# Reordered partition blocks for the node and adjacency loads, x1 traffic shared by two DMA queues, and a transposed path for the negated left logits

A Trainium2 kernel in raw Bass, reviewed for correctness before it was run.

## The reference

~~~python
import numpy as np
import jax
import jax.numpy as jnp
def _softmax(x, axis=-1):
    return jax.nn.softmax(x, axis=axis)
def _gelu(x):
    return jax.nn.gelu(x, approximate=True)
def _silu(x):
    return jax.nn.silu(x)
def _sigmoid(x):
    return jax.nn.sigmoid(x)
def _layernorm(x, axis=-1, eps=1e-05):
    m = jnp.mean(x, axis=axis, keepdims=True)
    v = jnp.var(x, axis=axis, keepdims=True)
    return (x - m) / jnp.sqrt(v + eps)
def _scatter_add(tgt, idx, src, axis=0):
    return tgt.at[idx].add(src)
def _segment_sum(src, seg, n):
    return jax.ops.segment_sum(src, seg, n)
kernel_name = 'mk_adj_preln_d2_adj_r2_5f3689'
def setup_inputs(seed: int=0):
    np.random.seed(seed)
    _w = jnp.asarray
    def _rec_inputs():
        import jax
        import jax.numpy as jnp
        _gk = jax.random.key(seed)
        x = -2.603e-05 + 0.05003 * jax.random.normal(jax.random.fold_in(_gk, 1), (4096, 128), jnp.float32)
        _w = (1.0 + jnp.arange(4096, dtype=jnp.float32)) ** (-0.5)
        _w = _w / _w.mean()
        _pij = jnp.clip(0.00390625 * _w[:, None] * _w[None, :], 0.0, 1.0)
        _a = jax.random.uniform(jax.random.fold_in(_gk, 2), (4096, 4096)) < _pij
        _a = jnp.logical_or(_a, jnp.eye(4096, dtype=bool))
        _af = _a.astype(jnp.float32)
        _af = _af / jnp.maximum(_af.sum(-1, keepdims=True), 1.0)
        adj = _af
        return (x, adj)
    x, adj = _rec_inputs()
    def _L0_gnn_setup():
        import jax, jax.numpy as jnp
        import numpy as np
        MIN_NORM = 1e-15
        BALL_EPS = 1e-05
        C_IN = 1.0
        C_OUT = 1.0
        def _artanh(x):
            x = jnp.clip(x, -1.0 + 1e-07, 1.0 - 1e-07)
            return 0.5 * (jnp.log1p(x) - jnp.log1p(-x))
        def _norm(x):
            return jnp.maximum(jnp.linalg.norm(x, axis=-1, keepdims=True), MIN_NORM)
        def proj(x, c):
            norm = _norm(x)
            maxnorm = (1.0 - BALL_EPS) / jnp.sqrt(c)
            return jnp.where(norm > maxnorm, x / norm * maxnorm, x)
        def expmap0(u, c):
            sc = jnp.sqrt(c)
            un = _norm(u)
            return jnp.tanh(sc * un) * u / (sc * un)
        def logmap0(p, c):
            sc = jnp.sqrt(c)
            pn = _norm(p)
            return _artanh(sc * pn) * p / (sc * pn)
        def mobius_matvec(m, x, c):
            sc = jnp.sqrt(c)
            xn = _norm(x)
            mx = x @ m.T
            mxn = _norm(mx)
            res = jnp.tanh(mxn / xn * _artanh(sc * xn)) * mx / (mxn * sc)
            zero_row = jnp.all(mx == 0, axis=-1, keepdims=True)
            return jnp.where(zero_row, jnp.zeros((), dtype=res.dtype), res)
        def mobius_add(x, y, c):
            x2 = jnp.sum(x * x, axis=-1, keepdims=True)
            y2 = jnp.sum(y * y, axis=-1, keepdims=True)
            xy = jnp.sum(x * y, axis=-1, keepdims=True)
            num = (1.0 + 2.0 * c * xy + c * y2) * x + (1.0 - c * x2) * y
            denom = 1.0 + 2.0 * c * xy + c * c * x2 * y2
            return num / jnp.maximum(denom, MIN_NORM)
        key = jax.random.key(seed)
        k1, k2, k3, k4 = jax.random.split(key, 4)
        N, D_IN, D_OUT = (4096, 128, 128)
        x = proj(0.05 * jax.random.normal(k1, (N, D_IN), dtype=jnp.float32), C_IN)
        adj = jax.random.uniform(k2, (N, N), dtype=jnp.float32)
        adj = adj / jnp.sum(adj, axis=1, keepdims=True)
        bound = np.sqrt(2.0) * np.sqrt(6.0 / (D_IN + D_OUT))
        weight = jax.random.uniform(k3, (D_OUT, D_IN), dtype=jnp.float32, minval=-bound, maxval=bound)
        bias = 0.01 * jax.random.normal(k4, (D_OUT,), dtype=jnp.float32)
        return {'x': x, 'adj': adj, 'weight': weight, 'bias': bias}
    _L0_gnn_all = _L0_gnn_setup()
    _L0_gnn_in = {k: v for k, v in _L0_gnn_all.items() if k in ('weight', 'bias')}
    del _L0_gnn_all
    def _L1_gnn_setup():
        import jax, jax.numpy as jnp
        import numpy as np
        N = 4096
        IN_DIM = 256
        HID = 128
        REL_DIM = 128
        key = jax.random.key(seed)
        ks = jax.random.split(key, 8)
        s = 1.0 / np.sqrt(IN_DIM)
        return {'relation': jax.random.normal(ks[0], (N, REL_DIM), dtype=jnp.float32), 'context': jax.random.normal(ks[1], (N, IN_DIM), dtype=jnp.float32), 'adj_tensor': jax.random.randint(ks[2], (N, N), 0, 2).astype(jnp.float32), 'W_common': jax.random.normal(ks[3], (HID, IN_DIM), dtype=jnp.float32) * s, 'w_left': jax.random.normal(ks[4], (HID,), dtype=jnp.float32) * (1.0 / np.sqrt(HID)), 'b_left': jax.random.normal(ks[5], (), dtype=jnp.float32) * 0.01, 'w_right': jax.random.normal(ks[6], (HID,), dtype=jnp.float32) * (1.0 / np.sqrt(HID)), 'b_right': jax.random.normal(ks[7], (), dtype=jnp.float32) * 0.01}
    _L1_gnn_all = _L1_gnn_setup()
    _L1_gnn_in = {k: v for k, v in _L1_gnn_all.items() if k in ('context', 'W_common', 'w_left', 'b_left', 'w_right', 'b_right')}
    del _L1_gnn_all
    return {'x': x, 'adj': adj, 'L0_gnn_weight': _L0_gnn_in['weight'], 'L0_gnn_bias': _L0_gnn_in['bias'], 'L1_gnn_context': _L1_gnn_in['context'], 'L1_gnn_W_common': _L1_gnn_in['W_common'], 'L1_gnn_w_left': _L1_gnn_in['w_left'], 'L1_gnn_b_left': _L1_gnn_in['b_left'], 'L1_gnn_w_right': _L1_gnn_in['w_right'], 'L1_gnn_b_right': _L1_gnn_in['b_right']}
def reference(x, adj, L0_gnn_weight, L0_gnn_bias, L1_gnn_context, L1_gnn_W_common, L1_gnn_w_left, L1_gnn_b_left, L1_gnn_w_right, L1_gnn_b_right):
    import jax
    import jax.numpy as jnp
    def _L0_gnn_ref(x, adj, weight, bias):
        import jax, jax.numpy as jnp
        import numpy as np
        MIN_NORM = 1e-15
        BALL_EPS = 1e-05
        C_IN = 1.0
        C_OUT = 1.0
        def _artanh(x):
            x = jnp.clip(x, -1.0 + 1e-07, 1.0 - 1e-07)
            return 0.5 * (jnp.log1p(x) - jnp.log1p(-x))
        def _norm(x):
            return jnp.maximum(jnp.linalg.norm(x, axis=-1, keepdims=True), MIN_NORM)
        def proj(x, c):
            norm = _norm(x)
            maxnorm = (1.0 - BALL_EPS) / jnp.sqrt(c)
            return jnp.where(norm > maxnorm, x / norm * maxnorm, x)
        def expmap0(u, c):
            sc = jnp.sqrt(c)
            un = _norm(u)
            return jnp.tanh(sc * un) * u / (sc * un)
        def logmap0(p, c):
            sc = jnp.sqrt(c)
            pn = _norm(p)
            return _artanh(sc * pn) * p / (sc * pn)
        def mobius_matvec(m, x, c):
            sc = jnp.sqrt(c)
            xn = _norm(x)
            mx = x @ m.T
            mxn = _norm(mx)
            res = jnp.tanh(mxn / xn * _artanh(sc * xn)) * mx / (mxn * sc)
            zero_row = jnp.all(mx == 0, axis=-1, keepdims=True)
            return jnp.where(zero_row, jnp.zeros((), dtype=res.dtype), res)
        def mobius_add(x, y, c):
            x2 = jnp.sum(x * x, axis=-1, keepdims=True)
            y2 = jnp.sum(y * y, axis=-1, keepdims=True)
            xy = jnp.sum(x * y, axis=-1, keepdims=True)
            num = (1.0 + 2.0 * c * xy + c * y2) * x + (1.0 - c * x2) * y
            denom = 1.0 + 2.0 * c * xy + c * c * x2 * y2
            return num / jnp.maximum(denom, MIN_NORM)
        h = proj(mobius_matvec(weight, x, C_IN), C_IN)
        hyp_bias = proj(expmap0(bias[None, :], C_IN), C_IN)
        h = proj(mobius_add(h, hyp_bias, C_IN), C_IN)
        x_tangent = logmap0(h, C_IN)
        support_t = adj @ x_tangent
        h = proj(expmap0(support_t, C_IN), C_IN)
        xt = jax.nn.relu(logmap0(h, C_IN))
        return proj(expmap0(xt, C_OUT), C_OUT)
    def _L1_gnn_ref(relation, context, adj_tensor, W_common, w_left, b_left, w_right, b_right):
        import jax, jax.numpy as jnp
        import numpy as np
        N = 4096
        IN_DIM = 256
        HID = 128
        REL_DIM = 128
        in_fts = context @ W_common.T
        left = in_fts @ w_left + b_left
        right = in_fts @ w_right + b_right
        logits = left[:, None] + right[None, :]
        logits = jnp.where(logits >= 0, logits, 0.2 * logits)
        logits = jnp.where(adj_tensor <= 0.0, -jnp.inf, logits)
        coefs = jax.nn.softmax(logits, axis=-1)
        x = coefs @ relation
        return jax.nn.relu(x)
    h = jnp.maximum(_layernorm(x, axis=-1), 0.0)
    x = x + _L0_gnn_ref(h, adj, L0_gnn_weight, L0_gnn_bias)
    h = jnp.maximum(_layernorm(x, axis=-1), 0.0)
    x = x + _L1_gnn_ref(h, L1_gnn_context, adj, L1_gnn_W_common, L1_gnn_w_left, L1_gnn_b_left, L1_gnn_w_right, L1_gnn_b_right)
    return x
_drawn_inputs = setup_inputs
def setup_inputs(seed=0):
    import zlib
    import numpy as np
    out = dict(_drawn_inputs(seed))
    spreads = {}
    factors = {}
    for name, (base, spread) in spreads.items():
        noise = np.random.default_rng([zlib.crc32(name.encode()), seed]).standard_normal(out[name].shape)
        drawn = base * np.exp(spread * noise) if base else spread * noise
        out[name] = jnp.asarray(drawn.astype(out[name].dtype))
    for name, factor in factors.items():
        out[name] = (out[name] * factor).astype(out[name].dtype)
    return out
~~~

## The kernel before

This version passed the check below.

Parts that the change does not touch are left out, as marked.

~~~python
import math
from contextlib import ExitStack
import concourse.bass as bass
from concourse import mybir
F32 = mybir.dt.float32
F16 = mybir.dt.float16
BF16 = mybir.dt.bfloat16
I8 = mybir.dt.int8
ALU = mybir.AluOpType
ACT = mybir.ActivationFunctionType
AX_X = mybir.AxisListType.X
RMAX = bass.bass_isa.ReduceOp.max
P = 128
Q = 32
NQ = P // Q
L = 4
CH = L * P
XSLOTS = 4
HB = 2
HALVES = L // HB
TSLOTS = 4
XT_AHEAD = 4
BESIDE = 8
LOW, HIGH = range(NQ // 2), range(NQ // 2, NQ)
MIN_NORM2 = 1e-30
MAX_NORM = 1.0 - 1e-5
ARTANH_RIM = 6.103033822758835
ARTANH_CLIP = 1.0 - 1e-7
LN_EPS = 1e-5
SLOPE = 0.2
SCALE = 4096.0
class Steps:
    def __init__(self, eng, sem, base=0):
        self.eng, self.sem, self.base, self.n = eng, sem, base, 0
    def __call__(self, ins):
        self.n += 1
        ins.then_inc(self.sem, 1)
        self.eng.wait_ge(self.sem, self.base + self.n)
def bass_two_graph_layers(nc, x, adj, weight, bias, context, w_common, w_left, b_left, w_right, b_right, out):
    N, D = x.shape
    C = context.shape[1]
    NK = N // P
    NC = N // CH
    TH = NC * HALVES
    GW = 2 * D + 2
    assert D == P and NC % 2 == 0 and NC >= 4 and w_common.shape == (P, C)
    with ExitStack() as ctx:
        def sb(name, shape, dt):
            return ctx.enter_context(nc.sbuf_tensor(name, shape, dt))
        def sem(name):
            return ctx.enter_context(nc.semaphore(name))
        mask = sb("mask", [P, NC, NK, CH], I8)
        h2_room = sb("h2_room", [P, NK * D * 4], I8)
        XT_BYTES = NK * D * 4
# ... lines 55 to 92 left out
        G = [None, None]
# ... lines 94 to 120 left out
        w_wide, Wc = tmp([2, P]), tmp([C])
        x_in, h, mx = tmp([NK, D]), tmp([NK, D]), tmp([NK, D + 1])
        W_in, WT, b_colv, hb_colv = tmp([D]), tmp([D + 1]), tmp([1]), tmp([1])
        bias_b, hb, b_sq = tmp([D]), tmp([D]), tmp([D])
# ... lines 125 to 129 left out
        last_part = NK // BESIDE - 1
        first_products, products = products_in(x_in), products_in(cx[:, last_part * BESIDE:, :])
        spare_at = (NC - 2) * L * D * 4
        def late(shape):
            nonlocal spare_at
            at = spare_at
            spare_at += math.prod(shape) * 4
            assert spare_at <= NK * D * 4
            return view(h2_room, at, shape, F32)
        v_rows, lr, extreme, neg_l = late([2, C]), late([2, NK]), late([2]), late([NK])
        wlr, top_row = late([4]), late([P])
        ps = ctx.enter_context(nc.psum_tensor("ps", [P, 8, 512], F32))
        acc = [ps[:, 0, :], ps[:, 1, :]]
        support, sq1, sq2 = (ps[:, n, :].rearrange("p (l d) -> p l d", l=L) for n in (5, 6, 7))
        ps_hT = [ps[:, 0, :], ps[:, 1, :]]
        ps_mx = [ps[:, n:n + 2, 0:2 * (D + 1)].rearrange("p n (a d) -> p n a d", a=2) for n in (2, 6)]
        ps_v, ps_W = ps[:, 4, :], ps[:, 5, 0:P + 1]
        nl_dram = nc.dram_tensor("neg_left", (NK, P), F32, kind="Internal").ap()
        top_dram = nc.dram_tensor("top_right", (P, 1), F32, kind="Internal").ap()
        weights_in, context_weights_in = sem("weights_in"), sem("context_weights_in")
        x_in_sem, cx_in = [sem(f"x_loaded_{l}") for l in range(L)], [sem(f"context_loaded_{l}") for l in range(L)]
        zeroed, ident_made, powers_made = sem("ident_zeroed"), sem("ident_made"), sem("powers_made")
        adj_in = [sem(f"adj_loaded_{s}") for s in range(XSLOTS)]
        block_turned, block_multiplied, half_signed = sem("block_turned"), sem("block_multiplied"), sem("half_signed")
        dve_step, pool_step, weight_heads, weights_summed = (sem("dve_step"), sem("pool_step"), sem("weight_heads"),
                                                            sem("weights_summed"))
# ... lines 156 to 159 left out
                                                          sem("h_ready"))
        hT_turned, hT_copied, h_squared = sem("hT_turned"), sem("hT_copied"), sem("h_squared")
        mx_done, mx_squared, mx_copied = sem("mx_done"), sem("mx_squared"), sem("mx_copied")
        roots_asked, roots_done = sem("roots_asked"), sem("roots_done")
        act_asked, act_done = sem("act_asked"), sem("act_done")
        tangent_scales, fb_ready, xt_ready = sem("tangent_scales"), sem("fb_ready"), sem("xt_ready")
        v_made, v_copied = sem("v_made"), sem("v_copied")
        beside_step, nl_stored, factors_ready = sem("beside_step"), sem("nl_stored"), sem("factors_ready")
        r_ready, top_ready = sem("r_ready"), sem("top_ready")
        top_stored, top_loaded = sem("top_stored"), sem("top_loaded")
        exponents_ready, exponentials_done = sem("exponents_ready"), sem("exponentials_done")
        post_step = sem("post_step")
        support_copied, support_turned = sem("support_copied"), sem("support_turned")
        relu_ready, u_squared, relu_squared = sem("relu_ready"), sem("u_squared"), sem("relu_squared")
        sums_ready, norms_ready = sem("sums_ready"), sem("norms_ready")
        shrunk_ready, tanh_ready = sem("shrunk_ready"), sem("tanh_ready")
        xk_loaded, x1_ready, x1_stored = sem("xk_loaded"), sem("x1_ready"), sem("x1_stored")
        var_ready, norm2_ready, h2_ready = sem("var_ready"), sem("norm2_ready"), sem("h2_ready")
        nl_loaded = [sem("nl_loaded_even"), sem("nl_loaded_odd")]
        weight_cols = sem("weight_cols")
# ... lines 180 to 185 left out
        y_relu, rest0_scaled, head0_ready = sem("y_relu"), sem("rest0_scaled"), sem("head0_ready")
        x1_loaded, y_ready, out_stored = sem("x1_loaded"), sem("y_ready"), sem("out_stored")
        def nodes(t):
            return t.rearrange("(s b l q) d -> s b q l d", b=NQ, l=L, q=Q)
        x_n, out_n = nodes(x), nodes(out)
        x_l, cx_l = (t.rearrange("(s b l q) d -> l b q s d", b=NQ, l=L, q=Q) for t in (x, context))
        adj_n = adj.rearrange("(s r p) (g b j) -> s g b p r j", r=CH // Q, p=Q, b=NQ, j=L * Q)
        def pick(view_, c):
            if isinstance(c, int):
                return view_[c]
            v = view_[bass.ds(c, 1)]
            names = "abdefg"[:len(v.shape) - 1]
            return v.rearrange(f"z {' '.join(names)} -> (z {names[0]}) {' '.join(names[1:])}")
        def chunked(eng, chunk):
            chunk(0, 0)
            chunk(1, 1)
# ... lines 202 to 206 left out
        def nl_count(c, parity):
            if isinstance(c, int):
                return 16 * (c // 2 + 1)
            return c * 8 + (8 if parity else 16)
        def slot(c, g):
            return g % 3 if isinstance(c, int) and c == 0 else (3, 4, 0, 1)[g % 4]
        def compared_by_dve(c, g):
            return L if isinstance(c, int) and c == 0 and g == 0 else HB
        def by_l(t, l, j=None):
            v = t.rearrange("p (s l) d -> p l s d", l=L)[:, l]
            return v if j is None else v[:, j * L:(j + 1) * L]
        def cols_l(t, l, j=None):
            v = t.rearrange("p (s l) -> p l s", l=L)[:, l]
            return v if j is None else v[:, j * L:(j + 1) * L]
        groups = [(u // 2, u % 2, [L * s + u // 2 for s in range(L * (u % 2), L * (u % 2) + L)])
                  for u in range(NK // L)]
        NG = len(groups)
        assert NK // L // 2 == L
        block = ctx.enter_context(nc.Block())
        @block.sync
        def _(sp):
            def load_nodes(t, src, into, blocks):
                for l in range(L):
                    for b in blocks:
                        sp.dma_start(by_l(t, l)[b * Q:(b + 1) * Q], src[l, b]).then_inc(into[l], 16)
            load_nodes(x_in, x_l, x_in_sem, LOW)
            def store_x1(p):
                sp.wait_ge(x1_ready, p + 1)
                os = pick(out_n, p)
                for b in range(NQ):
                    sp.dma_start(os[b], xk[b * Q:(b + 1) * Q]).then_inc(x1_stored, 16)
            def load_x(p):
                if not (isinstance(p, int) and p == 0):
                    sp.wait_ge(x1_stored, p * (16 * NQ))
                    sp.wait_ge(h2_ready, p)
                xs = pick(x_n, p)
                for b in range(NQ):
                    sp.dma_start(xk[b * Q:(b + 1) * Q], xs[b]).then_inc(xk_loaded, 16)
            def load(c, _):
                rows = pick(adj_n, c)
                for g in range(NC):
                    if not (isinstance(c, int) and c == 0 and g < XSLOTS):
                        sp.wait_ge(block_turned, c * NK + L * (g - XSLOTS + 1))
                    first_tiles = isinstance(c, int) and c == 0 and g < XSLOTS
                    for b in (0, 2, 1, 3) if first_tiles else LOW:
                        sp.dma_start(loaded[b * Q:(b + 1) * Q, g % XSLOTS], rows[g, b]).then_inc(
                            adj_in[g % XSLOTS], 16)
                    if isinstance(c, int) and c == 0 and g == XSLOTS - 1:
                        load_nodes(cx, cx_l, cx_in, range(NQ))
                    if g == 4 and not (isinstance(c, int) and c < 2):
                        store_x1(c - 2)
                    if g == 6 and not (isinstance(c, int) and c < 1):
                        load_x(c - 1)
            def neg_left_row(c, parity):
                sp.dma_start(nl[parity], (nl_dram[c * L:(c + 1) * L] if isinstance(c, int) else
                                          nl_dram[bass.ds(c * L, L)]).rearrange("(a l) p -> a (l p)", a=1)
                             .broadcast_to([P, CH])).then_inc(nl_loaded[parity], 16)
            chunked(sp, load)
            sp.wait_ge(nl_stored, 16)
            sp.wait_ge(block_turned, NC * NK - (XSLOTS - 1) * L)
            neg_left_row(0, 0)
            store_x1(NC - 2)
            load_x(NC - 1)
            def rows_out(p):
                os = pick(out_n, p)
                for b in range(NQ):
                    sp.dma_start(x1k[b * Q:(b + 1) * Q], os[b]).then_inc(x1_loaded, 16)
                sp.wait_ge(y_ready, p + 1)
                for b in range(NQ):
                    sp.dma_start(os[b], y[b * Q:(b + 1) * Q]).then_inc(out_stored, 16)
            def chunk_of_phase_2(c, parity):
                sp.wait_ge(parts_ready, c * NC - NC)
                neg_left_row(c, parity)
                rows_out(c - 2)
            store_x1(NC - 1)
            neg_left_row(1, 1)
            sp.wait_ge(x1_stored, NC * 16 * NQ)
            sp.wait_ge(rest_ready, NK)
            sp.wait_ge(rest0_ready, NC)
            with sp.Fori(1, NC // 2) as pair:
                chunk_of_phase_2(pair * 2, 0)
                chunk_of_phase_2(pair * 2 + 1, 1)
            rows_out(NC - 2)
            for b in range(NQ):
                sp.dma_start(x1k[b * Q:(b + 1) * Q], out_n[NC - 1, b]).then_inc(x1_loaded, 16)
            for l in range(0, L, 2):
                sp.wait_ge(y_ready, NC + l // 2)
                for b in range(NQ):
                    sp.dma_start(out_n[NC - 1, b][:, l:l + 2], y[b * Q:(b + 1) * Q, l:l + 2]).then_inc(out_stored, 16)
            sp.wait_ge(out_stored, (NC + 1) * 16 * NQ)
        @block.gpsimd
        def _(pool):
            for n, value in enumerate((SLOPE, SCALE, 0.0)):
                nc.gpsimd.memset(constants[:, n:n + 1], value)
            nc.gpsimd.memset(powers[:, 0:L], -0.5)
            nc.gpsimd.memset(powers[:, L:2 * L], 0.5).then_inc(powers_made, 1)
            nc.gpsimd.memset(ident[:], 0.0).then_inc(zeroed, 1)
            pool.wait_ge(zeroed, 1)
# ... lines 305 to 307 left out
            for n, w in enumerate((w_left, w_right)):
                pool.dma_start(wlr[:, n:n + 1], w.rearrange("(d a) -> d a", a=1)).then_inc(context_weights_in, 16)
            for n, w in enumerate((b_left, b_right)):
                pool.dma_start(wlr[:, 2 + n:3 + n], w.broadcast_to([P, 1])).then_inc(context_weights_in, 16)
            pool.wait_ge(powers_made, 1)
            inv_root, root = (powers[:, n:n + 1] for n in (0, L))
            def power(dst, src, exponent):
                n = src.shape[1]
                return nc.gpsimd.tensor_tensor(dst, src, exponent.broadcast_to([P, n]), ALU.pow)
            def square_h(u):
                l, j, ks = groups[u]
                pool.wait_ge(h_ready, L * (u + 1))
                nc.gpsimd.tensor_tensor(by_l(x_in, l, j), by_l(h, l, j), by_l(h, l, j), ALU.mult).then_inc(h_squared, 1)
            for l in range(L):
                pool.wait_ge(var0_ready, l + 1)
# ... lines 323 to 329 left out
            for u in range(NG + 1):
                if L - 2 <= u < NG:
                    square_h(u)
                if u >= 2 and u % 2 == 0:
# ... lines 334 to 336 left out
                    got = by_l(mx, l, j)[:, :, 0:D]
                    nc.gpsimd.tensor_tensor(by_l(h, l, j), got, got, ALU.mult).then_inc(mx_squared, 1)
            pool.wait_ge(context_weights_in, 16 * 5)
            nc.gpsimd.tensor_copy(w_wide, wlr[:, 0:2].unsqueeze(2).broadcast_to([P, 2, P])).then_inc(w_widened, 1)
            side, tt = Steps(pool, beside_step), nc.gpsimd.tensor_tensor
            def product_of(w, part):
                ks = slice(part * BESIDE, (part + 1) * BESIDE)
                room_of = first_products if part == last_part else products
                side(tt(room_of, cx[:, ks, :], v_rows[:, w, :].unsqueeze(1).broadcast_to([P, BESIDE, C]), ALU.mult))
            def sum_of(w, part):
                ks = slice(part * BESIDE, (part + 1) * BESIDE)
                room_of = first_products if part == last_part else products
                n = C // 2
                while n:
                    dst = room_of[:, :, 0:n] if n > 1 else lr[:, w, ks].unsqueeze(2)
                    side(tt(dst, room_of[:, :, 0:n], room_of[:, :, n:2 * n], ALU.add))
                    n //= 2
            def sums_and_rows():
                tt(r_col[:], lr[:, 1, :], wlr[:, 3:4].broadcast_to([P, NK]), ALU.add).then_inc(r_ready, 1)
                side(tt(lr[:, 0, :], lr[:, 0, :], wlr[:, 2:3].broadcast_to([P, NK]), ALU.add))
                side(tt(neg_l, constants[:, 2:3].broadcast_to([P, NK]), lr[:, 0, :], ALU.subtract))
                pool.dma_start(nl_dram.rearrange("k p -> p k"), neg_l, allow_slow_non_contiguous=True).then_inc(
                    nl_stored, 16)
            def store_largest():
                pool.wait_ge(top_ready, 1)
                pool.dma_start(top_dram, extreme[:, 0:1]).then_inc(top_stored, 16)
            def everyones_largest():
                pool.wait_ge(top_stored, 16)
                pool.dma_start(top_row, top_dram.rearrange("p a -> a p").broadcast_to([P, P])).then_inc(top_loaded, 16)
            def exponents():
                pool.wait_ge(top_ready, 2)
                R = extreme[:, 1:2].broadcast_to([P, NK])
                pool.wait_ge(nl_stored, 16)
                side(tt(a_col, lr[:, 0, :], R, ALU.add))
                side(tt(s1_col, r_col[:], R, ALU.subtract))
                side(tt(b_col, a_col, constants[:, 0:1].broadcast_to([P, NK]), ALU.mult))
                side(tt(s0_col, s1_col, constants[:, 0:1].broadcast_to([P, NK]), ALU.mult))
                nc.gpsimd.tensor_scalar(lr[:, 0, :], a_col, 0.0, None, ALU.max)
                side(nc.gpsimd.tensor_scalar(neg_l, a_col, 0.0, SLOPE, ALU.min, ALU.mult))
                side(tt(lr[:, 0, :], lr[:, 0, :], neg_l, ALU.add))
                tt(a_col, a_col, lr[:, 0, :], ALU.subtract).then_inc(exponents_ready, 1)
                tt(b_col, b_col, lr[:, 0, :], ALU.subtract).then_inc(exponents_ready, 1)
            def scaled_weights():
                pool.wait_ge(exponentials_done, 1)
                two = factors[:, 2:4, :].rearrange("p a k -> p (a k)")
                tt(two, two, constants[:, 1:2].broadcast_to([P, 2 * NK]), ALU.mult).then_inc(factors_ready, 1)
            part_order = [last_part] + list(range(last_part))
            turns = [(w, part) for part in part_order for w in range(2)]
            def beside(n):
                w, part = turns[n // 2] if n < 2 * len(turns) else (None, None)
                if part is not None:
                    product_of(w, part) if n % 2 == 0 else sum_of(w, part)
                elif n == 2 * len(turns):
# ... lines 390 to 396 left out
            def shrink(p):
                UI, RN, F, VN = (post[:, a:a + L] for a in (8, 12, 20, 24))
# ... lines 399 to 401 left out
                chain(nc.gpsimd.tensor_scalar(F, UI, ARTANH_RIM, 1.0, ALU.mult, ALU.min))
                tt(VN, F, RN, ALU.mult).then_inc(shrunk_ready, 1)
                chain(tt(post[:, 16:20], post[:, 4:8], powers[:, 0:L], ALU.pow))
            def residual(p):
                INV, TH_, TF, CO = (post[:, a:a + L] for a in (16, 28, 32, 56))
# ... lines 407 to 410 left out
                chain(tt(relu_u[:], relu_u[:], CO.unsqueeze(2).broadcast_to([P, L, D]), ALU.mult))
                pool.wait_ge(xk_loaded, p * (16 * NQ) + 16 * NQ)
                tt(xk[:], relu_u[:], xk[:], ALU.add).then_inc(x1_ready, 1)
            def affine(p):
                pool.wait_ge(var_ready, p + 1)
                chain = Steps(pool, post_step, p * POOL_POST + 6)
                nc.gpsimd.tensor_scalar(post[:, 44:48], mv[:, :, 0], -1.0, None, ALU.mult)
                chain(tt(post[:, 48:52], post[:, 40:44], powers[:, 0:L], ALU.pow))
                tt(post[:, 36:40], post[:, 44:48], post[:, 48:52], ALU.mult).then_inc(norm2_ready, 1)
            POOL_POST = 7
            pool.wait_ge(v_copied, 1)
            for l in range(L):
                pool.wait_ge(cx_in[l], 16 * NQ)
            pool.wait_ge(xt_ready, NK)
            beside(0)
# ... lines 426 to 436 left out
            for g in range(NC):
                ks, place_of = (slice(n * L, n * L + L) for n in (g, (g - 1) % NC))
                scaled, head, rest = h2[:, place_of, :], G[0][:, ks, 0:D], G[0][:, ks, D:2 * D]
                pool.wait_ge(h2_ready, g + 1)
                if g:
                    pool.wait_ge(rest_ready, g * L)
# ... lines 443 to 446 left out
                pool.wait_ge(head0_ready, g + 1)
                nc.gpsimd.tensor_tensor(rest, scaled, head, ALU.subtract).then_inc(rest0_ready, 1)
                if g == 1:
                    shrink(NC - 1)
# ... lines 451 to 454 left out
            def last_steps(c, parity):
                step = Steps(pool, pool_step, c)
                pool.wait_ge(recip_ready, c + 1)
                if not (isinstance(c, int) and c == 0):
                    pool.wait_ge(out_stored, c * (16 * NQ))
                step(nc.gpsimd.tensor_tensor(y, summed[:, :, 0:D], summed[:, :, D:2 * D], ALU.add))
                ins = nc.gpsimd.tensor_tensor(y, y, post[:, 52:52 + L].unsqueeze(2).broadcast_to([P, L, D]), ALU.mult)
                ins.then_inc(summed_read, 1)
                pool.wait_ge(y_relu, c + 1)
                pool.wait_ge(x1_loaded, c * (16 * NQ) + 16 * NQ)
                nc.gpsimd.tensor_tensor(y, y, x1k, ALU.add).then_inc(y_ready, 1)
            last_steps(0, 0)
            last_steps(1, 1)
# ... lines 468 to 472 left out
        def _(pe):
# ... lines 474 to 476 left out
            pe.wait_ge(bias_ready, 1)
            pe.matmul(ps_W[:, P:P + 1], W_in, hb_colv, start=True, stop=True).then_inc(small_turned, 1)
            for u in range(NG + 1):
                if u < NG:
# ... lines 481 to 509 left out
            def product(c, parity):
# ... lines 511 to 513 left out
                for k in range(NK):
                    pe.wait_ge(block_turned, c * NK + k + 1)
                    if number and c == 0:
                        pe.wait_ge(xt_ready, k + 1)
# ... lines 518 to 523 left out
            def attend(c, parity):
                number = isinstance(c, int)
                for g in range(NC):
                    pe.wait_ge(parts_ready, c * NC + g + 1)
                    for t in range(L):
# ... lines 529 to 535 left out
                        for kk in range(L):
                            k = g * L + kk
                            if number and c == 0 and t == 0:
                                pe.wait_ge(rest_ready, k + 1)
                                pe.wait_ge(rest0_ready, g + 1)
# ... lines 541 to 543 left out
                        if g == NC - 1:
                            mm.then_inc(rows_summed, 1)
                        elif t == L - 1:
                            mm.then_inc(parts_used, 1)
            chunked(pe, attend)
        @block.scalar
        def _(act):
            def load_x_high(l):
                for b in HIGH:
                    act.dma_start(by_l(x_in, l)[b * Q:(b + 1) * Q], x_l[l, b]).then_inc(x_in_sem[l], 16)
            load_x_high(0)
            act.dma_start(W_in, weight).then_inc(weights_in, 16)
            act.dma_start(b_colv, bias.rearrange("(d a) -> d a", a=1)).then_inc(weights_in, 16)
            act.dma_start(bias_b, bias.rearrange("(a d) -> a d", a=1).broadcast_to([P, D])).then_inc(weights_in, 16)
            def load_high(rows, g):
                for b in HIGH:
                    act.dma_start(loaded[b * Q:(b + 1) * Q, g % XSLOTS], rows[g, b]).then_inc(adj_in[g % XSLOTS], 16)
            for l in range(1, L):
                load_x_high(l)
            def copy_hT(u):
                act.wait_ge(hT_turned, u + 1)
                if u >= 2:
                    act.wait_ge(mx_done, u - 1)
                nc.scalar.activation(hT[:, u % 2, :], ps_hT[u % 2], ACT.Copy).then_inc(hT_copied, 1)
            def copy_mx(u):
                l, j, ks = groups[u]
                act.wait_ge(mx_done, u + 1)
                nc.scalar.activation(by_l(mx, l, j).rearrange("p (n a) d -> p n a d", a=2), ps_mx[u % 2],
                                     ACT.Copy).then_inc(mx_copied, 1)
            for u, (l, j, ks) in enumerate(groups):
                act.wait_ge(affine_ready, l + 1)
                for k in ks:
                    nc.scalar.activation(h[:, k, :], x_in[:, k, :], ACT.Relu, bias=sv[:, 3, k:k + 1],
                                         scale=sv[:, 2, k:k + 1]).then_inc(h_ready, 1)
                if u == 0:
# ... lines 579 to 591 left out
            for n, (asked, count, fn, row, rows, done) in enumerate((
# ... lines 593 to 596 left out
                act.wait_ge(asked, count)
                nc.scalar.activation(sv[:, row:row + rows, :], sv[:, row:row + rows, :], fn).then_inc(done, 1)
                if n == 0:
                    act.wait_ge(v_made, 1)
# ... lines 601 to 609 left out
            def post_steps(p):
# ... lines 611 to 623 left out
                def normed():
# ... lines 625 to 627 left out
                    for l in range(L):
                        dst = (h2[:, row + l, :] if isinstance(p, int) else
                               h2[:, bass.ds(row + l, 1), :].rearrange("p o d -> p (o d)"))
                        ins = nc.scalar.activation(dst, xk[:, l, :], ACT.Relu, bias=post[:, 36 + l:37 + l],
                                                   scale=post[:, 48 + l:49 + l])
                    ins.then_inc(h2_ready, 1)
                return copy, squares, tanh, normed
            acc_of = [None]
            def signs(c, parity):
                number = isinstance(c, int)
                acc_of[0] = acc[1 - parity]
                steps = {}
                if c >= 1:
                    copy, squares, tanh, _ = post_steps(c - 1)
                    steps = {0: copy, 4: squares, 9: tanh}
                if c >= 2:
                    steps[2] = post_steps(c - 2)[3]
                if c == NC - 1:
                    steps[7] = exponentials
                mc = mask[:, c] if number else mask[:, bass.ds(c, 1)].rearrange("p o k i -> p (o k) i")
                rows = pick(adj_n, c)
                further = None if number and c == NC - 1 else adj_n[c + 1] if number else pick(adj_n, c + 1)
                for half in range(TH):
                    act.wait_ge(block_turned, c * NK + HB * (half + 1))
                    slots = half % HALVES * HB
                    nc.scalar.activation(mc[:, half * HB:(half + 1) * HB, :], turned[:, slots:slots + HB, :],
                                         ACT.Sign).then_inc(half_signed, 1)
                    if number and c == 0:
                        for k in range(XT_AHEAD + half * HB, min(NK, XT_AHEAD + (half + 1) * HB)):
                            bias_part(k)
                    if half in steps:
                        steps[half]()
                    if half % HALVES == HALVES - 1:
                        tile = half // HALVES + XSLOTS
                        if tile < NC:
                            load_high(rows, tile)
                        elif further is not None:
                            load_high(further, tile - NC)
            def exponentials():
                act.wait_ge(exponents_ready, 2)
                every = factors[:].rearrange("p a k -> p (a k)")
                nc.scalar.activation(every, every, ACT.Exp).then_inc(exponentials_done, 1)
            for c in range(NC):
                signs(c, c % 2)
            acc_of[0] = acc[1]
            last_copy, last_squares, last_tanh, last_normed = post_steps(NC - 1)
            last_copy()
            post_steps(NC - 2)[3]()
            act.wait_ge(half_signed, NC * TH)
            def heads(g):
                act.wait_ge(h2_ready, g + 1)
                for k in range(g * L, g * L + L):
                    nc.scalar.activation(G[1][:, k, 0:D], h2[:, k, :], ACT.Copy,
                                         scale=s1_col[:, k:k + 1]).then_inc(head_ready, 1)
            def edges(c, parity):
                number = isinstance(c, int)
                mc = mask[:, c] if number else mask[:, bass.ds(c, 1)].rearrange("p o k i -> p (o k) i")
                for g in range(NC):
# ... lines 686 to 694 left out
                    else:
                        act.wait_ge(parts_used, c * (NC - 1) + g - 3 if g > 3 else
                                    c * (NC - 1) - (NC - 1) + g + 5)
                    nc.scalar.activation(neg[slot(c, g)], mc[:, g * L:(g + 1) * L, :], ACT.Relu,
# ... lines 699 to 732 left out
        def _(dve):
# ... lines 734 to 740 left out
            for l in range(L):
                dve.wait_ge(x_in_sem[l], 16 * NQ)
                ks = range(l, NK, L)
                for k in ks:
# ... lines 745 to 750 left out
                step(ins)
                v.tensor_scalar(cols_l(sv[:, 0, :], l), by_l(mv0, l)[:, :, 1], LN_EPS, None, ALU.add).then_inc(
                    var0_ready, 1)
                if l == 1:
# ... lines 755 to 768 left out
            def turn_block(c, k):
                g, l = k // L, k % L
                if l == 0:
                    dve.wait_ge(adj_in[g % XSLOTS], c * (16 * NQ * NC // XSLOTS) + 16 * NQ * (g // XSLOTS + 1))
                if not (isinstance(c, int) and c == 0 and k < TSLOTS):
                    dve.wait_ge(block_multiplied, c * NK + k - TSLOTS + 1)
                    if k % HB == 0:
                        dve.wait_ge(half_signed, c * TH + (k - TSLOTS) // HB + 1)
                v.transpose(
                    turned[:, k % TSLOTS, :].rearrange("p (l b i) -> p b l i", l=L, b=NQ),
                    loaded[:, g % XSLOTS, :, l * Q:(l + 1) * Q].rearrange("p (b l) q -> p b l q", b=NQ)).then_inc(
                    block_turned, 1)
            for u in range(NG + 2):
                if u < NG:
                    l, j, ks = groups[u]
                    dve.wait_ge(h_squared, u + 1)
                    v.reduce_sum(cols_l(sv[:, 5, :], l, j), by_l(x_in, l, j), AX_X)
                if NG - TSLOTS <= u < NG:
                    turn_block(0, u - (NG - TSLOTS))
                if u >= 2:
                    l, j, ks = groups[u - 2]
                    if u % 2 == 0:
                        dve.wait_ge(mx_squared, u // 2)
                    else:
                        dve.wait_ge(mx_copied, u - 1)
                        dve.wait_ge(h_squared, u - 1)
                        got = by_l(mx, l, j)[:, :, 0:D]
                        step(v.tensor_tensor(by_l(h, l, j), got, got, ALU.mult))
                    ins = v.reduce_sum(cols_l(sv[:, 6, :], l, j), by_l(h, l, j), AX_X)
            step(ins)
            HN, MN, P1, X2, T1, T2 = (sv[:, n, :] for n in (5, 6, 10, 12, 13, 14))
            MB = mx[:, :, D]
# ... lines 801 to 827 left out
            XY = sv[:, 16, :]
            step(v.tensor_tensor(XY, P1, MB, ALU.mult))
            step(v.tensor_scalar(XY, XY, 2.0, 1.0, ALU.mult, ALU.add))
            A, B, DEN = sv[:, 17, :], sv[:, 18, :], sv[:, 19, :]
# ... lines 832 to 857 left out
            POST = 3
            def post_steps(p):
                first = isinstance(p, int) and p == 0
                chain = Steps(dve, dve_step, p * POST + step.n)
                def relu():
                    dve.wait_ge(support_turned, p + 1)
                    if not first:
                        dve.wait_ge(x1_ready, p)
                    v.tensor_scalar(relu_u[:], support, 0.0, None, ALU.max).then_inc(relu_ready, 1)
                def sums_u():
# ... lines 868 to 873 left out
                def spread(ls):
                    if ls[0] == 0:
                        dve.wait_ge(x1_ready, p + 1)
                    for l in ls:
                        ins = v.bn_stats(stats[:, l, :], xk[:, l, :])
# ... lines 879 to 888 left out
            def turn(c, parity):
                number = isinstance(c, int)
                steps = {} if number and c == 0 else post_steps(c - 1)
                for k in range(NK):
                    if not (number and c == 0 and k < TSLOTS):
                        turn_block(c, k)
                    if number and c == 0:
                        tangent(k)
                    if k in steps:
                        steps[k]()
                    if c == NC - 2 and k == 15:
                        dve.wait_ge(r_ready, 1)
                        v.reduce_max(extreme[:, 0:1], r_col[:], AX_X).then_inc(top_ready, 1)
                    if c == NC - 1 and k == 3:
                        dve.wait_ge(top_loaded, 16)
                        v.reduce_max(extreme[:, 1:2], top_row, AX_X).then_inc(top_ready, 1)
            for c in range(NC):
                turn(c, c % 2)
            last = [f for _, f in sorted(post_steps(NC - 1).items())]
            def compare(c, parity, g):
                if isinstance(c, int) and c == 0 and g == 0:
                    dve.wait_ge(block_multiplied, (NC - 1) * NK + NK // 2)
                    dve.wait_ge(nl_loaded[0], 16)
                else:
                    dve.wait_ge(edges_ready, c * NC + g + 1)
                for kk in range(compared_by_dve(c, g)):
# ... lines 915 to 919 left out
            dve.wait_ge(block_multiplied, NC * NK)
            dve.wait_ge(half_signed, NC * TH)
            dve.wait_ge(factors_ready, 1)
            for w, s_col in ((0, s0_col), (1, s1_col)):
# ... lines 924 to 930 left out
            def rests(g, part):
                first = g * L + part * HB if g else 0
                for k in range(first, g * L + (part + 1) * HB) if g or part else ():
                    dve.wait_ge(head_ready, k + 1)
                    v.scalar_tensor_tensor(out=G[1][:, k, D:2 * D], in0=h2[:, k, :], scalar=s1_col[:, k:k + 1],
                                           in1=G[1][:, k, 0:D], op0=ALU.mult, op1=ALU.subtract).then_inc(
                        rest_ready, 1)
            def split(c, parity):
# ... lines 939 to 987 left out
            for l in range(0, L, 2):
                take(NC - 1, l)
                take(NC - 1, l + 1)
                if l == 0:
                    dve.wait_ge(out_stored, (NC - 1) * (16 * NQ))
                two = slice(l, l + 2)
                dve.wait_ge(rows_taken, (NC - 1) * L + l + 2)
# ... lines 995 to 999 left out
                final(ins)
                dve.wait_ge(x1_loaded, NC * (16 * NQ))
                v.tensor_tensor(y[:, two], y[:, two], x1k[:, two], ALU.add).then_inc(y_ready, 1)
_INS = ['x', 'adj', 'L0_gnn_weight', 'L0_gnn_bias', 'L1_gnn_context', 'L1_gnn_W_common', 'L1_gnn_w_left',
        'L1_gnn_b_left', 'L1_gnn_w_right', 'L1_gnn_b_right']
_OUTS = [((4096, 128), 'float32')]
def kernel(**inputs):
# ... lines 1007 to 1012 left out
    for name in _INS:
# ... lines 1014 to 1017 left out
        args.append(nc.dram_tensor(f"in_{name}_dram", a.shape, _mybir.dt.from_np(a.dtype), kind="ExternalInput").ap())
    for i, (shape, dtype) in enumerate(_OUTS):
        dt = _mybir.dt.from_np(_np.dtype(dtype))
        args.append(nc.dram_tensor(f"out_{i}_dram", shape, dt, kind="ExternalOutput").ap())
# ... lines 1022 to 1025 left out
~~~

## The change

The change permutes the four 128-column runs over the partition quadrants with `RUN`, so that the SP and ACT queues read neighbouring runs of an adjacency row at the same time. SP's tile loads now wait on `half_signed`, the point at which ACT issues its own half. The x1 stores and x reloads are split between the two queues. The negated left logits are turned by the Vector engine into `neg_rows`, so that four row-wise DMAs replace one element-wise scatter to DRAM.

~~~diff
--- before.py
+++ after.py
@@ -20,9 +20,11 @@
 HALVES = L // HB
 TSLOTS = 4
 XT_AHEAD = 4
 BESIDE = 8
+STORE_AT, LOAD_AT = 4, 7
 LOW, HIGH = range(NQ // 2), range(NQ // 2, NQ)
+RUN = (0, 2, 1, 3)
 MIN_NORM2 = 1e-30
 MAX_NORM = 1.0 - 1e-5
 ARTANH_RIM = 6.103033822758835
 ARTANH_CLIP = 1.0 - 1e-7
@@ -136,9 +138,10 @@
             spare_at += math.prod(shape) * 4
             assert spare_at <= NK * D * 4
             return view(h2_room, at, shape, F32)
         v_rows, lr, extreme, neg_l = late([2, C]), late([2, NK]), late([2]), late([NK])
-        wlr, top_row = late([4]), late([P])
+        wlr, top_row, neg_rows = late([4]), late([P]), late([NK])
+        assert NK == Q
         ps = ctx.enter_context(nc.psum_tensor("ps", [P, 8, 512], F32))
         acc = [ps[:, 0, :], ps[:, 1, :]]
         support, sq1, sq2 = (ps[:, n, :].rearrange("p (l d) -> p l d", l=L) for n in (5, 6, 7))
         ps_hT = [ps[:, 0, :], ps[:, 1, :]]
@@ -165,8 +168,9 @@
         tangent_scales, fb_ready, xt_ready = sem("tangent_scales"), sem("fb_ready"), sem("xt_ready")
         v_made, v_copied = sem("v_made"), sem("v_copied")
         beside_step, nl_stored, factors_ready = sem("beside_step"), sem("nl_stored"), sem("factors_ready")
         r_ready, top_ready = sem("r_ready"), sem("top_ready")
+        neg_ready, neg_turned = sem("neg_ready"), sem("neg_turned")
         top_stored, top_loaded = sem("top_stored"), sem("top_loaded")
         exponents_ready, exponentials_done = sem("exponents_ready"), sem("exponentials_done")
         post_step = sem("post_step")
         support_copied, support_turned = sem("support_copied"), sem("support_turned")
@@ -221,65 +225,65 @@
         groups = [(u // 2, u % 2, [L * s + u // 2 for s in range(L * (u % 2), L * (u % 2) + L)])
                   for u in range(NK // L)]
         NG = len(groups)
         assert NK // L // 2 == L
+        def store_x1(eng, p, blocks):
+            eng.wait_ge(x1_ready, p + 1)
+            for b in blocks:
+                eng.dma_start(out_n[p, RUN[b]], xk[b * Q:(b + 1) * Q]).then_inc(x1_stored, 16)
+        def load_x(eng, p, blocks):
+            if p:
+                eng.wait_ge(x1_stored, p * (16 * NQ))
+                eng.wait_ge(h2_ready, p)
+            for b in blocks:
+                eng.dma_start(xk[b * Q:(b + 1) * Q], x_n[p, RUN[b]]).then_inc(xk_loaded, 16)
         block = ctx.enter_context(nc.Block())
         @block.sync
         def _(sp):
             def load_nodes(t, src, into, blocks):
                 for l in range(L):
                     for b in blocks:
-                        sp.dma_start(by_l(t, l)[b * Q:(b + 1) * Q], src[l, b]).then_inc(into[l], 16)
+                        sp.dma_start(by_l(t, l)[b * Q:(b + 1) * Q], src[l, RUN[b]]).then_inc(into[l], 16)
             load_nodes(x_in, x_l, x_in_sem, LOW)
-            def store_x1(p):
-                sp.wait_ge(x1_ready, p + 1)
-                os = pick(out_n, p)
-                for b in range(NQ):
-                    sp.dma_start(os[b], xk[b * Q:(b + 1) * Q]).then_inc(x1_stored, 16)
-            def load_x(p):
-                if not (isinstance(p, int) and p == 0):
-                    sp.wait_ge(x1_stored, p * (16 * NQ))
-                    sp.wait_ge(h2_ready, p)
-                xs = pick(x_n, p)
-                for b in range(NQ):
-                    sp.dma_start(xk[b * Q:(b + 1) * Q], xs[b]).then_inc(xk_loaded, 16)
-            def load(c, _):
-                rows = pick(adj_n, c)
+            for l in range(L):
+                sp.wait_ge(x_in_sem[l], 16 * NQ)
+            def load(c):
                 for g in range(NC):
-                    if not (isinstance(c, int) and c == 0 and g < XSLOTS):
-                        sp.wait_ge(block_turned, c * NK + L * (g - XSLOTS + 1))
-                    first_tiles = isinstance(c, int) and c == 0 and g < XSLOTS
+                    first_tiles = c == 0 and g < XSLOTS
+                    if not first_tiles:
+                        sp.wait_ge(half_signed, c * TH + HALVES * (g - XSLOTS + 1))
                     for b in (0, 2, 1, 3) if first_tiles else LOW:
-                        sp.dma_start(loaded[b * Q:(b + 1) * Q, g % XSLOTS], rows[g, b]).then_inc(
+                        sp.dma_start(loaded[b * Q:(b + 1) * Q, g % XSLOTS], adj_n[c, g, RUN[b]]).then_inc(
                             adj_in[g % XSLOTS], 16)
-                    if isinstance(c, int) and c == 0 and g == XSLOTS - 1:
+                    if c == 0 and g == XSLOTS - 1:
                         load_nodes(cx, cx_l, cx_in, range(NQ))
-                    if g == 4 and not (isinstance(c, int) and c < 2):
-                        store_x1(c - 2)
-                    if g == 6 and not (isinstance(c, int) and c < 1):
-                        load_x(c - 1)
+                    if g == STORE_AT and c >= 2:
+                        store_x1(sp, c - 2, LOW)
+                    if g == LOAD_AT and c >= 1:
+                        load_x(sp, c - 1, LOW)
             def neg_left_row(c, parity):
                 sp.dma_start(nl[parity], (nl_dram[c * L:(c + 1) * L] if isinstance(c, int) else
                                           nl_dram[bass.ds(c * L, L)]).rearrange("(a l) p -> a (l p)", a=1)
                              .broadcast_to([P, CH])).then_inc(nl_loaded[parity], 16)
-            chunked(sp, load)
-            sp.wait_ge(nl_stored, 16)
+            for c in range(NC):
+                load(c)
+            sp.wait_ge(nl_stored, 16 * NQ)
             sp.wait_ge(block_turned, NC * NK - (XSLOTS - 1) * L)
             neg_left_row(0, 0)
-            store_x1(NC - 2)
-            load_x(NC - 1)
+            store_x1(sp, NC - 2, range(NQ))
+            load_x(sp, NC - 1, range(NQ))
             def rows_out(p):
                 os = pick(out_n, p)
                 for b in range(NQ):
-                    sp.dma_start(x1k[b * Q:(b + 1) * Q], os[b]).then_inc(x1_loaded, 16)
+                    sp.dma_start(x1k[b * Q:(b + 1) * Q], os[RUN[b]]).then_inc(x1_loaded, 16)
                 sp.wait_ge(y_ready, p + 1)
                 for b in range(NQ):
-                    sp.dma_start(os[b], y[b * Q:(b + 1) * Q]).then_inc(out_stored, 16)
+                    sp.dma_start(os[RUN[b]], y[b * Q:(b + 1) * Q]).then_inc(out_stored, 16)
             def chunk_of_phase_2(c, parity):
                 sp.wait_ge(parts_ready, c * NC - NC)
                 neg_left_row(c, parity)
                 rows_out(c - 2)
-            store_x1(NC - 1)
+            store_x1(sp, NC - 1, range(NQ))
             neg_left_row(1, 1)
             sp.wait_ge(x1_stored, NC * 16 * NQ)
             sp.wait_ge(rest_ready, NK)
             sp.wait_ge(rest0_ready, NC)
@@ -287,13 +291,13 @@
                 chunk_of_phase_2(pair * 2, 0)
                 chunk_of_phase_2(pair * 2 + 1, 1)
             rows_out(NC - 2)
             for b in range(NQ):
-                sp.dma_start(x1k[b * Q:(b + 1) * Q], out_n[NC - 1, b]).then_inc(x1_loaded, 16)
+                sp.dma_start(x1k[b * Q:(b + 1) * Q], out_n[NC - 1, RUN[b]]).then_inc(x1_loaded, 16)
             for l in range(0, L, 2):
                 sp.wait_ge(y_ready, NC + l // 2)
                 for b in range(NQ):
-                    sp.dma_start(out_n[NC - 1, b][:, l:l + 2], y[b * Q:(b + 1) * Q, l:l + 2]).then_inc(out_stored, 16)
+                    sp.dma_start(out_n[NC - 1, RUN[b]][:, l:l + 2], y[b * Q:(b + 1) * Q, l:l + 2]).then_inc(out_stored, 16)
             sp.wait_ge(out_stored, (NC + 1) * 16 * NQ)
         @block.gpsimd
         def _(pool):
             for n, value in enumerate((SLOPE, SCALE, 0.0)):
@@ -353,21 +357,21 @@
                     n //= 2
             def sums_and_rows():
                 tt(r_col[:], lr[:, 1, :], wlr[:, 3:4].broadcast_to([P, NK]), ALU.add).then_inc(r_ready, 1)
                 side(tt(lr[:, 0, :], lr[:, 0, :], wlr[:, 2:3].broadcast_to([P, NK]), ALU.add))
-                side(tt(neg_l, constants[:, 2:3].broadcast_to([P, NK]), lr[:, 0, :], ALU.subtract))
-                pool.dma_start(nl_dram.rearrange("k p -> p k"), neg_l, allow_slow_non_contiguous=True).then_inc(
-                    nl_stored, 16)
+                tt(neg_l, constants[:, 2:3].broadcast_to([P, NK]), lr[:, 0, :], ALU.subtract).then_inc(neg_ready, 1)
             def store_largest():
+                pool.wait_ge(neg_turned, 1)
+                for b in range(NQ):
+                    pool.dma_start(nl_dram[:, b * Q:(b + 1) * Q], neg_rows[b * Q:(b + 1) * Q]).then_inc(nl_stored, 16)
                 pool.wait_ge(top_ready, 1)
                 pool.dma_start(top_dram, extreme[:, 0:1]).then_inc(top_stored, 16)
             def everyones_largest():
                 pool.wait_ge(top_stored, 16)
                 pool.dma_start(top_row, top_dram.rearrange("p a -> a p").broadcast_to([P, P])).then_inc(top_loaded, 16)
             def exponents():
                 pool.wait_ge(top_ready, 2)
                 R = extreme[:, 1:2].broadcast_to([P, NK])
-                pool.wait_ge(nl_stored, 16)
                 side(tt(a_col, lr[:, 0, :], R, ALU.add))
                 side(tt(s1_col, r_col[:], R, ALU.subtract))
                 side(tt(b_col, a_col, constants[:, 0:1].broadcast_to([P, NK]), ALU.mult))
                 side(tt(s0_col, s1_col, constants[:, 0:1].broadcast_to([P, NK]), ALU.mult))
@@ -549,16 +553,16 @@
         @block.scalar
         def _(act):
             def load_x_high(l):
                 for b in HIGH:
-                    act.dma_start(by_l(x_in, l)[b * Q:(b + 1) * Q], x_l[l, b]).then_inc(x_in_sem[l], 16)
+                    act.dma_start(by_l(x_in, l)[b * Q:(b + 1) * Q], x_l[l, RUN[b]]).then_inc(x_in_sem[l], 16)
             load_x_high(0)
             act.dma_start(W_in, weight).then_inc(weights_in, 16)
             act.dma_start(b_colv, bias.rearrange("(d a) -> d a", a=1)).then_inc(weights_in, 16)
             act.dma_start(bias_b, bias.rearrange("(a d) -> a d", a=1).broadcast_to([P, D])).then_inc(weights_in, 16)
             def load_high(rows, g):
                 for b in HIGH:
-                    act.dma_start(loaded[b * Q:(b + 1) * Q, g % XSLOTS], rows[g, b]).then_inc(adj_in[g % XSLOTS], 16)
+                    act.dma_start(loaded[b * Q:(b + 1) * Q, g % XSLOTS], rows[g, RUN[b]]).then_inc(adj_in[g % XSLOTS], 16)
             for l in range(1, L):
                 load_x_high(l)
             def copy_hT(u):
                 act.wait_ge(hT_turned, u + 1)
@@ -644,10 +648,8 @@
                     steps[2] = post_steps(c - 2)[3]
                 if c == NC - 1:
                     steps[7] = exponentials
                 mc = mask[:, c] if number else mask[:, bass.ds(c, 1)].rearrange("p o k i -> p (o k) i")
-                rows = pick(adj_n, c)
-                further = None if number and c == NC - 1 else adj_n[c + 1] if number else pick(adj_n, c + 1)
                 for half in range(TH):
                     act.wait_ge(block_turned, c * NK + HB * (half + 1))
                     slots = half % HALVES * HB
                     nc.scalar.activation(mc[:, half * HB:(half + 1) * HB, :], turned[:, slots:slots + HB, :],
@@ -659,11 +661,15 @@
                         steps[half]()
                     if half % HALVES == HALVES - 1:
                         tile = half // HALVES + XSLOTS
                         if tile < NC:
-                            load_high(rows, tile)
-                        elif further is not None:
-                            load_high(further, tile - NC)
+                            load_high(adj_n[c], tile)
+                        elif c < NC - 1:
+                            load_high(adj_n[c + 1], tile - NC)
+                        if tile == STORE_AT and c >= 2:
+                            store_x1(act, c - 2, HIGH)
+                        if tile == LOAD_AT and c >= 1:
+                            load_x(act, c - 1, HIGH)
             def exponentials():
                 act.wait_ge(exponents_ready, 2)
                 every = factors[:].rearrange("p a k -> p (a k)")
                 nc.scalar.activation(every, every, ACT.Exp).then_inc(exponentials_done, 1)
@@ -774,11 +780,11 @@
                     dve.wait_ge(block_multiplied, c * NK + k - TSLOTS + 1)
                     if k % HB == 0:
                         dve.wait_ge(half_signed, c * TH + (k - TSLOTS) // HB + 1)
                 v.transpose(
-                    turned[:, k % TSLOTS, :].rearrange("p (l b i) -> p b l i", l=L, b=NQ),
-                    loaded[:, g % XSLOTS, :, l * Q:(l + 1) * Q].rearrange("p (b l) q -> p b l q", b=NQ)).then_inc(
-                    block_turned, 1)
+                    turned[:, k % TSLOTS, :].rearrange("p (l o h i) -> p h o l i", l=L, o=2, h=2),
+                    loaded[:, g % XSLOTS, :, l * Q:(l + 1) * Q].rearrange("p (h o l) q -> p h o l q", h=2, o=2)
+                ).then_inc(block_turned, 1)
             for u in range(NG + 2):
                 if u < NG:
                     l, j, ks = groups[u]
                     dve.wait_ge(h_squared, u + 1)
@@ -898,8 +904,10 @@
                         steps[k]()
                     if c == NC - 2 and k == 15:
                         dve.wait_ge(r_ready, 1)
                         v.reduce_max(extreme[:, 0:1], r_col[:], AX_X).then_inc(top_ready, 1)
+                        dve.wait_ge(neg_ready, 1)
+                        v.transpose(neg_rows, neg_l).then_inc(neg_turned, 1)
                     if c == NC - 1 and k == 3:
                         dve.wait_ge(top_loaded, 16)
                         v.reduce_max(extreme[:, 1:2], top_row, AX_X).then_inc(top_ready, 1)
             for c in range(NC):
~~~

## The check

The check is the build for the chip, then a run in the instruction-level simulator with its race detector on. The run must end, and the outputs must be finite and agree with the reference within bounds. The ways it can end:

A. it passes
B. a data race: two accesses to the same memory (SBUF, PSUM or DRAM) that nothing orders, a PSUM bank conflict among them
C. a semaphore race: a wait that different increments can meet, or an increment or clear that is not ordered with a wait and can change what the wait sees
D. deadlock or hang: instructions wait on each other for ever, whether the build finds the cycle, the simulator stops, or the run times out
E. NaN or inf turns up in an output or on the way
F. wrong values: finite, but they differ from the reference by more than the check allows
G. a read of memory that was never written or still holds another tile's data, or an access out of bounds
H. the build refuses the kernel: no space, an operand or instruction that the hardware rules do not allow, or a check of the builder such as low-precision accumulation
I. the chip stops the program with an error

## The review, before the run

**Permutation.** Partition block b now holds node block `RUN[b]`, with `RUN = (0, 2, 1, 3)`.
- Destination rows: the source splits r as `(h o l)`, so the node block is 2h+o. The output `(l o h i)` puts it in partition block 2o+h. Block 1 (o=0, h=1) gets node block 2, and block 2 gets 1, which matches `RUN`.
- Contraction side: `loaded[b*Q:(b+1)*Q]` takes `adj_n[c, g, RUN[b]]` on SP and `rows[g, RUN[b]]` on ACT. The same map is used for `x_l`, `cx_l`, `x_n`, `out_n`, the x1k reloads and both forms of the final store. No visible node DMA keeps the old order.
- `nl`, `mask` and `r_col` are indexed by partition, so they need no map.

**Transpose operand.** The output of `turn_block` now has four free dimensions, with steps 32, 64, 128 and 1, which do not merge in that order. The input merges to two. The Trainium skill (SBUF — State Buffer) describes an operand as a start address with a 4-D layout and a separate channel count. Four free dimensions should therefore fit, unless the transpose takes a narrower form. This deserves the least trust.

**Adjacency slots.** SP waits for `half_signed >= c*16 + 2*(g-3)`. ACT signs that half only after `block_turned >= c*32 + 4*(g-3)`, the old bound. The order transpose, Sign, SP load is transitive. For g=0, c≥1 the value is 16(c-1)+10, so tile 4 of the previous chunk is signed, the right slot owner. ACT already issued its half of each tile at that point, so no new cycle appears.

**xk traffic.**
- Store p gives 32 from SP and 32 from ACT for p=0..5, and 64 from SP for p=6 and 7. The total is 512, as `NC * 16 * NQ` asks.
- Loads follow the same pattern: p=0..6 split, p=7 by SP alone.
- Each load waits for `x1_stored >= 64p` and `h2_ready >= p`. Store p needs residual p, which needs both halves of load p, so later increments cannot meet either queue's earlier wait.
- The Vector engine's `bn_stats` reads reach `h2_ready` through `var_ready` and `norm2_ready`.
- ACT's new wait at half 1 of chunk c asks for x1_ready c-1. DVE's `spread` for c-2 waits for that value inside `turn(c-1)`, before any block of chunk c that ACT signs. It cannot block a producer.
- At half 7 ACT waits for h2_ready c-1, which it produced at half 2. SP's store was issued at g=4.

**Negated logits.**
- The tensor op now signals `neg_ready`. DVE waits, transposes and signals `neg_turned`. Pool waits for that before the four DMAs.
- `neg_rows[b*32+k, i]` is `neg_l[b*32+i, k]`, stored at `nl_dram[k, b*32+i]`, the old content.
- SP waits for 64, matching four increments of 16.
- `exponents` no longer waits for `nl_stored`. It overwrites `neg_l`, which only DVE now reads, and `neg_turned` orders that.
- DVE already waited there for `r_ready`. `neg_ready` follows two Pool operations later, so there is no cycle.

**Reuse of `neg_rows`.** Late space starts at byte 12288 and `neg_rows` occupies 15256 to 15384, within 16384. The last chunk's h2 rows overwrite it. The old chain through `exponents` is gone. However, SP passes `wait_ge(nl_stored, 16 * NQ)` before `load_x(sp, NC - 1, ...)`. Then `xk_loaded`, residual, `x1_ready`, statistics, `norm2_ready` and `normed` follow, so the write is ordered.

**Start and end.** SP's wait on `x_in_sem` needs ACT's HIGH loads, which ACT issues unconditionally at its start. Phase 2 still waits for all x1 stores before reading `out`.

**Numerics.** Only summation order inside a contraction changes.

Chances: A 83, B 4, C 2, D 2, E 1, F 2, G 1, H 5, I 0.

Forecast: A

## The result

The version passed the check. It also gave the right result on a Trainium2 chip.

## Which parts matter

Each of these was run through the same check:

- the change without its part at lines 295 to 369 (from `sp.dma_start(out_n[NC - 1, b][:, l:l + 2], y[b * Q:(b + 1) * Q, l:l + `) of the kernel before: deadlocked ("DeadlockException: Deadlock detected! / simulate(): machine quiescent with 16 timeline(s) still parked — deadlock: /   core 0 I-1340: parked on DeviceAcquire { device: Engine { engine: PE, component: WAIT_STAGE }, role: OTHER, parts: DeviceParts { mask: 65535, mode: 0 } }")

## Why

The version passed the check and gave the right result on a chip. One run with a part left out bears on it directly. The other accounts below rest on the printed code.

**Negated logits.** In code order, Pool's `sums_and_rows` ends with `.then_inc(neg_ready, 1)`. `store_largest` then begins with `pool.wait_ge(neg_turned, 1)`. DVE sits between them, in `turn` at `c == NC - 2 and k == 15`: it waits for `neg_ready`, transposes, and increments `neg_turned`. Later, SP waits with `sp.wait_ge(nl_stored, 16 * NQ)`, which is 64, and four DMAs give 16 each.

The run without the part at lines 295 to 369 restores the old Pool code. That code never increments `neg_ready`, and its single DMA gives `nl_stored` only 16. DVE, the waiter, stands after block 15 of the seventh chunk. The increment it needs, earlier in Pool's program, no longer exists. `block_turned` then stops, so PE, ACT and SP wait in turn. This agrees with "machine quiescent with 16 timeline(s) still parked". The message names a PE wait stage but no semaphore, so the chain is read from the code.

**Reuse of `neg_l` and `neg_rows`.** `exponents` lost its wait on `nl_stored` and still overwrites `neg_l`. It waits for `top_ready` 2, which needs `top_loaded`, then `top_stored`, then the DMA that `store_largest` issues after `neg_turned`. The transpose has therefore read `neg_l` first. `neg_rows` takes bytes 15256 to 15384, inside the last chunk's h2 rows. SP passes its wait for 64 before `load_x(sp, NC - 1, range(NQ))`, and that load leads through the residual and the statistics to the last `normed`. Pool's `scaled` of `g = 0` lies in the same rows, since `(g - 1) % NC` is 7 there, and it is used before the last chunk's h2 exists. The lines that write it are left out, so the chain through SP does not show what orders that write after the four DMAs have read `neg_rows`. A wait left at 16 could pass before all four DMAs had landed, so that wait alone would not hold `neg_left_row(0, 0)` back (not run).

**Adjacency slots.** Tile g waits for `c * TH + HALVES * (g - XSLOTS + 1)`. For g=4 this is 16c+2: both halves of tile 0, the slot's last owner, are signed. ACT signs only after `block_turned`, so DVE's read precedes SP's overwrite. Dropping the `+ 1` would remove that order for the tile still being read (not run).

**Permutation.** `RUN` swaps blocks 1 and 2 and is its own inverse. Partition block 2o+h holds node block 2h+o, on the loads and in the transpose `(l o h i)` against `(h o l)`. A store that kept the plain `b` would swap rows in `out`. The left-out run removed `RUN` from the last chunk's store too, but it deadlocked before any output was compared, so it says nothing of this slip.

**Split x traffic.** Each store and each load still totals 64. Load p waits for `p * (16 * NQ)` stores and for `h2_ready` p. Store p needs the residual after both halves of load p, so no increment from a later trip can meet an earlier wait.

The build accepted the transpose's four free dimensions. No run isolates the permutation, the slot wait or the split, and some aliasing and Pool steps are in left-out lines.

## On a chip

This version was run on a Trainium2 chip and gave the right result, though one run does not try every timing of the two DMA queues. The Trainium skill (DMA: Bandwidth & Descriptors) says that only the full semaphore count means all the data has landed; the code waits for 64 per tile, per x load and for the negated logits, with no later transfer on the same semaphore allowed to start first. Whether the change makes the kernel faster is not shown.

## The review in hindsight

The forecast was right. The deciding step was pairing every new increment with its wait: "DVE waits, transposes and signals `neg_turned`" and "SP waits for 64, matching four increments of 16". The left-out run breaks exactly that pairing and hangs. The replacement it found for the removed `nl_stored` wait, through `load_x(sp, NC - 1, ...)`, orders the last chunk's h2 write. It does not cover Pool's `scaled` of `g = 0`, which uses the same rows earlier; the review did not name that writer.

The transpose operand was given the least trust, and the build accepted it.

There is a second gap. The review did not treat the move of the x load from tile 6 to `LOAD_AT` 7. SP now waits there for `half_signed` 16c+8, which needs 16 blocks turned instead of 12. DVE's `spread` waits on `x1_ready`, which needs that load, so a `spread` placed before 16 blocks of its chunk are turned would have closed a cycle. ACT's `9: tanh` already needs 20 turned blocks. If the residual waits for it, in lines left out above, `spread` has to come later in any case. The point could have been named and closed that way.

## What to carry to other kernels

When one transfer is replaced by a chain across engines, change the producer's increments, the relay's waits and the consumer's total together: here the relay and the new total without the new producer hung the whole machine. When a wait is deleted, name the other chain that now orders each buffer it protected, for every later writer of those bytes. When a DMA is split over queues, wait for the full total of all parts, since the Trainium skill (DMA: Bandwidth & Descriptors) says a smaller count does not tell which bytes have landed.
